# Edge-bias transposes get their own PSUM bank and semaphore, and the vector engine's per-tile steps are reordered

A Trainium2 kernel in raw Bass, reviewed for correctness before it was run.

## The reference

~~~python
import numpy as np
import jax
import jax.numpy as jnp
def _softmax(x, axis=-1):
    return jax.nn.softmax(x, axis=axis)
def _gelu(x):
    return jax.nn.gelu(x, approximate=True)
def _silu(x):
    return jax.nn.silu(x)
def _sigmoid(x):
    return jax.nn.sigmoid(x)
def _layernorm(x, axis=-1, eps=1e-05):
    m = jnp.mean(x, axis=axis, keepdims=True)
    v = jnp.var(x, axis=axis, keepdims=True)
    return (x - m) / jnp.sqrt(v + eps)
def _scatter_add(tgt, idx, src, axis=0):
    return tgt.at[idx].add(src)
def _segment_sum(src, seg, n):
    return jax.ops.segment_sum(src, seg, n)
kernel_name = 'mk_cond_seq_d1_seqx_r2_fe01f2'
def setup_inputs(seed: int=0):
    np.random.seed(seed)
    _w = jnp.asarray
    def _rec_inputs():
        import jax
        import jax.numpy as jnp
        _rk = jax.random.key(seed)
        x = 1.648e-05 + 1 * jax.random.normal(jax.random.fold_in(_rk, 1), (2, 2048, 512), jnp.float32)
        _lenS = 2048 - jax.random.randint(jax.random.fold_in(_rk, 7), (2,), 0, max(1, 2048 // 4) + 1, jnp.int32)
        _lenS2 = 2048 - jax.random.randint(jax.random.fold_in(_rk, 8), (2,), 0, max(1, 2048 // 4) + 1, jnp.int32)
        cond_1024 = 0.00191187 + 0.999416 * jax.random.normal(jax.random.fold_in(_rk, 11), (2, 512), jnp.float32)
        _validS = jnp.arange(2048)[None, :] < _lenS[:, None]
        _validS2 = jnp.arange(2048)[None, :] < _lenS2[:, None]
        _causal = jnp.tril(jnp.ones((2048, 2048), dtype=bool))
        mask_BxSxSx11_ik0 = jnp.where(jnp.ones((2, 2048, 2048, 11), dtype=bool), 0, 1).astype(jnp.int32)
        return (x, cond_1024, mask_BxSxSx11_ik0)
    x, cond_1024, mask_BxSxSx11_ik0 = _rec_inputs()
    def _L0_cond_setup():
        import jax, jax.numpy as jnp
        import numpy as np
        NONGT = 20
        H = 16
        NEG = -9000000000000000.0
        def _gat_attention(self_feat, cond_adj, label_bias, Wq, bq, Wk, bk, Wout, bout):
            B, N, F = self_feat.shape
            ng = min(NONGT, N)
            dh = F // H
            kv = self_feat[:, :ng]
            qh = (self_feat @ Wq.T + bq).reshape(B, N, H, dh)
            kh = (kv @ Wk.T + bk).reshape(B, ng, H, dh)
            aff = jnp.einsum('bnhd,bmhd->bnhm', qh, kh) * (1.0 / np.sqrt(dh))
            mask = cond_adj[:, :, None, :] > 0
            aff = jnp.where(mask, aff, NEG) + label_bias[:, :, None, :]
            w = jax.nn.softmax(aff, axis=-1)
            out_t = jnp.einsum('bnhm,bmf->bnhf', w, kv)
            out = jnp.einsum('bnhf,hgf->bnhg', out_t, Wout) + bout.reshape(H, F // H)
            return out.reshape(B, N, F)
        def _forward(v, q, adj, W_self, b_self, w_bias, b_bias, Wq, bq, Wk, bk, Wout, bout):
            adj_f = adj.astype(jnp.float32)
            exp_v = v
            row_zero = exp_v.sum(-1) == 0
            q_exp = jnp.where(row_zero[..., None], 0.0, q[:, None, :])
            vcq = jnp.concatenate([exp_v, q_exp], axis=-1)
            self_feat = vcq @ W_self.T + b_self
            output = self_feat
            for d in range(2):
                A = adj_f if d == 0 else jnp.swapaxes(adj_f, 1, 2)
                A = A[:, :, :NONGT, :]
                cond = A.sum(-1)
                vb = A @ w_bias + b_bias
                output = output + _gat_attention(self_feat, cond, vb, Wq[d], bq[d], Wk[d], bk[d], Wout[d], bout[d])
            rel = jax.nn.relu(output)
            return exp_v + rel
        key = jax.random.key(seed)
        ks = jax.random.split(key, 8)
        B, N, L, F, Q = (128, 36, 11, 512, 512)
        IN = F + Q
        s = 0.02
        return {'v': jax.random.normal(ks[0], (B, N, F), jnp.float32), 'q': jax.random.normal(ks[1], (B, Q), jnp.float32), 'adj': jax.random.randint(ks[2], (B, N, N, L), 0, 2, jnp.int32), 'W_self': jax.random.normal(ks[3], (F, IN), jnp.float32) * s, 'b_self': jnp.zeros((F,), jnp.float32), 'w_bias': jax.random.normal(ks[4], (L,), jnp.float32) * s, 'b_bias': jnp.zeros((), jnp.float32), 'Wq': jax.random.normal(ks[5], (2, F, F), jnp.float32) * s, 'bq': jnp.zeros((2, F), jnp.float32), 'Wk': jax.random.normal(ks[6], (2, F, F), jnp.float32) * s, 'bk': jnp.zeros((2, F), jnp.float32), 'Wout': jax.random.normal(ks[7], (2, H, F // H, F), jnp.float32) * s, 'bout': jnp.zeros((2, F), jnp.float32)}
    _L0_cond_all = _L0_cond_setup()
    _L0_cond_in = {k: v for k, v in _L0_cond_all.items() if k in ('W_self', 'b_self', 'w_bias', 'b_bias', 'Wq', 'bq', 'Wk', 'bk', 'Wout', 'bout')}
    del _L0_cond_all
    return {'x': x, 'cond_1024': cond_1024, 'mask_BxSxSx11_ik0': mask_BxSxSx11_ik0, 'L0_cond_W_self': _L0_cond_in['W_self'], 'L0_cond_b_self': _L0_cond_in['b_self'], 'L0_cond_w_bias': _L0_cond_in['w_bias'], 'L0_cond_b_bias': _L0_cond_in['b_bias'], 'L0_cond_Wq': _L0_cond_in['Wq'], 'L0_cond_bq': _L0_cond_in['bq'], 'L0_cond_Wk': _L0_cond_in['Wk'], 'L0_cond_bk': _L0_cond_in['bk'], 'L0_cond_Wout': _L0_cond_in['Wout'], 'L0_cond_bout': _L0_cond_in['bout']}
def reference(x, cond_1024, mask_BxSxSx11_ik0, L0_cond_W_self, L0_cond_b_self, L0_cond_w_bias, L0_cond_b_bias, L0_cond_Wq, L0_cond_bq, L0_cond_Wk, L0_cond_bk, L0_cond_Wout, L0_cond_bout):
    import jax
    import jax.numpy as jnp
    def _L0_cond_ref(v, q, adj, W_self, b_self, w_bias, b_bias, Wq, bq, Wk, bk, Wout, bout):
        import jax, jax.numpy as jnp
        import numpy as np
        NONGT = 20
        H = 16
        NEG = -9000000000000000.0
        def _gat_attention(self_feat, cond_adj, label_bias, Wq, bq, Wk, bk, Wout, bout):
            B, N, F = self_feat.shape
            ng = min(NONGT, N)
            dh = F // H
            kv = self_feat[:, :ng]
            qh = (self_feat @ Wq.T + bq).reshape(B, N, H, dh)
            kh = (kv @ Wk.T + bk).reshape(B, ng, H, dh)
            aff = jnp.einsum('bnhd,bmhd->bnhm', qh, kh) * (1.0 / np.sqrt(dh))
            mask = cond_adj[:, :, None, :] > 0
            aff = jnp.where(mask, aff, NEG) + label_bias[:, :, None, :]
            w = jax.nn.softmax(aff, axis=-1)
            out_t = jnp.einsum('bnhm,bmf->bnhf', w, kv)
            out = jnp.einsum('bnhf,hgf->bnhg', out_t, Wout) + bout.reshape(H, F // H)
            return out.reshape(B, N, F)
        def _forward(v, q, adj, W_self, b_self, w_bias, b_bias, Wq, bq, Wk, bk, Wout, bout):
            adj_f = adj.astype(jnp.float32)
            exp_v = v
            row_zero = exp_v.sum(-1) == 0
            q_exp = jnp.where(row_zero[..., None], 0.0, q[:, None, :])
            vcq = jnp.concatenate([exp_v, q_exp], axis=-1)
            self_feat = vcq @ W_self.T + b_self
            output = self_feat
            for d in range(2):
                A = adj_f if d == 0 else jnp.swapaxes(adj_f, 1, 2)
                A = A[:, :, :NONGT, :]
                cond = A.sum(-1)
                vb = A @ w_bias + b_bias
                output = output + _gat_attention(self_feat, cond, vb, Wq[d], bq[d], Wk[d], bk[d], Wout[d], bout[d])
            rel = jax.nn.relu(output)
            return exp_v + rel
        return _forward(v, q, adj, W_self, b_self, w_bias, b_bias, Wq, bq, Wk, bk, Wout, bout)
    x = _L0_cond_ref(x, cond_1024, mask_BxSxSx11_ik0, L0_cond_W_self, L0_cond_b_self, L0_cond_w_bias, L0_cond_b_bias, L0_cond_Wq, L0_cond_bq, L0_cond_Wk, L0_cond_bk, L0_cond_Wout, L0_cond_bout)
    return x
_drawn_inputs = setup_inputs
def setup_inputs(seed=0):
    import zlib
    import numpy as np
    out = dict(_drawn_inputs(seed))
    spreads = {'L0_cond_b_self': (0.0, 0.1),
     'L0_cond_bq': (0.0, 0.1),
     'L0_cond_bk': (0.0, 0.1),
     'L0_cond_bout': (0.0, 0.1)}
    factors = {}
    for name, (base, spread) in spreads.items():
        noise = np.random.default_rng([zlib.crc32(name.encode()), seed]).standard_normal(out[name].shape)
        drawn = base * np.exp(spread * noise) if base else spread * noise
        out[name] = jnp.asarray(drawn.astype(out[name].dtype))
    for name, factor in factors.items():
        out[name] = (out[name] * factor).astype(out[name].dtype)
    return out
~~~

## The kernel before

This version passed the check below.

~~~python
from contextlib import ExitStack
import concourse.bass as bass
from concourse import mybir
F32 = mybir.dt.float32
F32R = mybir.dt.float32r
I32 = mybir.dt.int32
ALU = mybir.AluOpType
ACT = mybir.ActivationFunctionType
AX_X = mybir.AxisListType.X
P = 128
B = 2
F = 512
H = 16
DH = F // H
NG = 20
ND = 2
L = 11
DM = ND * NG
HM = H * DM
HALF = HM // 2
KC = F // P
TPG = 4
HPG = 3
NB = (H + HPG - 1) // HPG
BK = HPG * DM
BF = HPG * DH
Z_ROW = BK
VB_Z = 2 * DM
VB_K = VB_Z + 4
NEG = -9000000000000000.0
HUGE = 3.0e38
SCALE = float(DH) ** -0.5
C_BSELF = 0
C_BQ = C_BSELF + KC
C_BK = C_BQ + ND * KC
C_Q = C_BK + ND * KC
C_WB = C_Q + KC * B
C_BB = C_WB + L
NCOLS = C_BB + 1
def build(nc, x, xT, x20, adj, wselfT, w1, wqT, wkT, woT, cols, bout, out):
    G = x.shape[0]
    GPB = G // B
    N20 = B * NG
    with ExitStack() as ctx:
        def sb(name, shape, dt=F32):
            return ctx.enter_context(nc.sbuf_tensor(name, shape, dt))
        def sem(name):
            return ctx.enter_context(nc.semaphore(name))
        def sems(name, n):
            return [sem(f"{name}{j}") for j in range(n)]
        wself_sb = sb("wself_sb", [P, 2 * KC, F])
        w1_sb = sb("w1_sb", [P, KC, F])
        wq_sb = sb("wq_sb", [P, ND, KC, F])
        wkwo_sb = sb("wkwo_sb", [P, ND, KC, F])
        cols_sb = sb("cols_sb", [P, NCOLS])
        ident = sb("ident", [P, P])
        ones = sb("ones", [P, P])
        x20_sb = sb("x20_sb", [N20, F])
        vcq = sb("vcq", [P, 2 * KC, N20 + B])
        z20 = sb("z20", [P, N20])
        s20T = sb("s20T", [P, KC, N20 + B + 1])
        keyblk = sb("keyblk", [P, ND * KC, B, 4, NG])
        qc = sb("qc", [P, ND * KC, B + 1])
        ws_hi = sb("ws_hi", [P, KC, F], F32R)
        ws_lo = sb("ws_lo", [P, KC, F], F32R)
        g_hi = sb("g_hi", [P, B, KC, HM], F32R)
        g_lo = sb("g_lo", [P, B, KC, HM], F32R)
        rep = sb("rep", [P, B, HM], F32R)
        rep_f = sb("rep_f", [P, HM])
        vblk = sb("vblk", [P, B, F])
        bout_sb = sb("bout_sb", [B + 1, ND, F])
        m_sb = sb("m_sb", [P, ND * KC, F])
        gc_hi = wq_sb[0:B + 1, 0, :, :].rearrange("p a b -> p (a b)")[:, 0:B * HM]\
            .rearrange("p (b n) -> p b n", b=B)
        gc_lo = wq_sb[0:B + 1, 1, :, :].rearrange("p a b -> p (a b)")[:, 0:B * HM]\
            .rearrange("p (b n) -> p b n", b=B)
        v_sb = w1_sb[0:N20, 0:ND, :]
        crow = w1_sb[0:B + 1, ND, :]
        m_flat = m_sb[:, :, :].rearrange("p a b -> p (a b)")
        logit = m_flat[:, 0:HM]
        expd = m_flat[:, HM:2 * HM]
        wT = m_flat[:, 2 * HM:2 * HM + NB * P]
        outb = m_flat[:, 2 * HM + NB * P:2 * HM + NB * P + 2 * F].rearrange("p (s n) -> p s n", s=2)
        xT_sb = sb("xT_sb", [P, TPG, KC, P])
        xh = sb("xh", [P, TPG, KC, P], F32R)
        xl = sb("xl", [P, TPG, KC, P], F32R)
        x_sb = sb("x_sb", [P, TPG, F])
        rowsum = sb("rowsum", [P, TPG])
        rs_junk = sb("rs_junk", [P, F])
        adj_sb = sb("adj_sb", [P, TPG, L, DM], I32)
        vb = sb("vb", [P, TPG, DM])
        cond = sb("cond", [P, TPG, DM])
        negvb = sb("negvb", [P, TPG, DM])
        cap_next = sb("cap_next", [P, TPG, DM])
        cap = sb("cap", [P, TPG, DM])
        vbn = sb("vbn", [P, TPG, P])
        vbT = sb("vbT", [P, 2, P], F32R)
        mx = sb("mx", [P, H * ND])
        den = sb("den", [P, H * ND])
        rden = sb("rden", [P, H * ND])
        w = sb("w", [P, NB, P])
        def ps(name, shape):
            return ctx.enter_context(nc.psum_tensor(name, shape, F32))
        lgP = ps("lgP", [P, 2, 512])
        outP = [ps("outP0", [P, 512]), ps("outP1", [P, 512])]
        trP = ps("trP", [P, 2, 512])
        auxP = [ps("auxP0", [P, 512]), ps("auxP1", [P, 512])]
        foldP = [lgP[:, 0, :], lgP[:, 1, :], outP[0][:, :], outP[1][:, :]]
        x20_in, cols_in, w1_in, bout_in = sem("x20_in"), sem("cols_in"), sem("w1_in"), sem("bout_in")
        wself_in = sems("wself_in", 2)
        wq_in, wk_in, wo_in = sems("wq_in", ND), sem("wk_in"), sem("wo_in")
        consts_ready, keyblk_zeroed, bout_zeroed = sem("consts_ready"), sem("keyblk_zeroed"), sem("bout_zeroed")
        vbn_set, w_set, vblk_zeroed = sem("vbn_set"), sem("w_set"), sem("vblk_zeroed")
        x20T_done, vcqx_ready, sum20_done, z20_ready, vcq_ready = (
            sem("x20T_done"), sem("vcqx_ready"), sem("sum20_done"), sem("z20_ready"), sem("vcq_ready"))
        s20_done, s20_ready = sem("s20_done"), sem("s20_ready")
        m_done, m_ready = sem("m_done"), sem("m_ready")
        k_done, key_ready, qc_done, qc_ready = sem("k_done"), sem("key_ready"), sem("qc_done"), sem("qc_ready")
        fold_done, fold_hi, fold_lo = sem("fold_done"), sem("fold_hi"), sem("fold_lo")
        v_done, v_ready, crow_done, crow_ready = sem("v_done"), sem("v_ready"), sem("crow_done"), sem("crow_ready")
        vblk_in, rep_in, rep_ready, rep_step = sem("vblk_in"), sem("rep_in"), sem("rep_ready"), sem("rep_step")
        ws_hi_ready, ws_lo_ready = sem("ws_hi_ready"), sem("ws_lo_ready")
        vb01_done, vb01_ready, vbT_ready = sem("vb01_done"), sem("vb01_ready"), sem("vbT_ready")
        xT_in, x_in = sems("xT_in", TPG), sems("x_in", TPG)
        adj_in, adj_used = sem("adj_in"), sem("adj_used")
        xh_ready, xl_ready, rowsum_ready, z_ready = sem("xh_ready"), sem("xl_ready"), sem("rowsum_ready"), sem("z_ready")
        vb_step, vb_ready, cap_ready = sem("vb_step"), sem("vb_ready"), sem("cap_ready")
        lg_done, self_done = sem("lg_done"), sems("self_done", TPG)
        masked, max_ready, shifted, exp_ready = sem("masked"), sem("max_ready"), sem("shifted"), sem("exp_ready")
        den_ready, rden_ready, w_ready = sem("den_ready"), sem("rden_ready"), sem("w_ready")
        tr_done, tr_copied = sem("tr_done"), sem("tr_copied")
        pv_done, fin_ready, stored = sem("pv_done"), sem("fin_ready"), sems("stored", 2)
        W_STEPS = 3
        TR_COPIES = 2
        VB_STEPS = L + 4
        def slot_of(i, k):
            return i + k // TPG, k % TPG
        def free(eng, s, n):
            if not (isinstance(n, int) and n <= 0):
                eng.wait_ge(s, n)
        block = ctx.enter_context(nc.Block())
        @block.sync
        def _(sp):
            sp.dma_start(x20_sb[:, :], x20).then_inc(x20_in, 16)
            sp.dma_start(cols_sb[:, :], cols).then_inc(cols_in, 16)
            for half in range(2):
                sp.dma_start(wself_sb[:, half * KC:(half + 1) * KC, :],
                             wselfT[half * F:(half + 1) * F, :].rearrange("(c p) n -> p c n", p=P))\
                    .then_inc(wself_in[half], 16)
            sp.dma_start(w1_sb[:, :, :], w1.rearrange("(c p) n -> p c n", p=P)).then_inc(w1_in, 16)
            for d in range(ND):
                sp.dma_start(wq_sb[:, d, :, :], wqT[d].rearrange("(c p) n -> p c n", p=P)).then_inc(wq_in[d], 16)
            for d in range(ND):
                sp.dma_start(wkwo_sb[:, d, :, :], wkT[d].rearrange("(c p) n -> p c n", p=P)).then_inc(wk_in, 16)
            sp.dma_start(adj_sb[:, :, :, :], adj[0]).then_inc(adj_in, 16)
            for k in range(2):
                sp.dma_start(xT_sb[:, k, :, :], xT[0, k]).then_inc(xT_in[k], 16)
                sp.dma_start(x_sb[:, k, :], x[0, k]).then_inc(x_in[k], 16)
            sp.wait_ge(bout_zeroed, 1)
            sp.dma_start(bout_sb[B:B + 1, :, :], bout).then_inc(bout_in, 16)
            sp.wait_ge(k_done, 1)
            for d in range(ND):
                sp.dma_start(wkwo_sb[:, d, :, :], woT[d].rearrange("(c p) n -> p c n", p=P)).then_inc(wo_in, 16)
            for k in range(2, TPG):
                sp.dma_start(xT_sb[:, k, :, :], xT[0, k]).then_inc(xT_in[k], 16)
                sp.dma_start(x_sb[:, k, :], x[0, k]).then_inc(x_in[k], 16)
            sp.wait_ge(fold_hi, KC * (KC + 1))
            sp.wait_ge(fold_lo, KC * (KC + 1))
            sp.wait_ge(rep_ready, 2)
            for b in range(B):
                for r, src in enumerate((gc_hi[b:b + 1, b, :], gc_lo[b:b + 1, b, :],
                                         gc_hi[B:B + 1, b, :], gc_lo[B:B + 1, b, :])):
                    sp.dma_start(rep[VB_Z + r:VB_Z + r + 1, b, :].bitcast(F32), src).then_inc(rep_in, 16)
            sp.wait_ge(v_ready, ND)
            sp.wait_ge(vblk_zeroed, 1)
            for b in range(B):
                for d in range(ND):
                    for j in range(HPG):
                        r = slice(j * DM + d * NG, j * DM + (d + 1) * NG)
                        sp.dma_start(vblk[r, b, :].rearrange("p (h n) -> p h n", n=DH)[:, j::HPG, :],
                                     v_sb[b * NG:(b + 1) * NG, d, :].rearrange("p (h n) -> p h n", n=DH)[:, j::HPG, :])\
                            .then_inc(vblk_in, 16)
            sp.wait_ge(crow_ready, 2)
            for b in range(B):
                sp.dma_start(vblk[Z_ROW:Z_ROW + 1, b, :], crow[b:b + 1, :]).then_inc(vblk_in, 16)
                sp.dma_start(vblk[Z_ROW + 1:Z_ROW + 2, b, :], crow[B:B + 1, :]).then_inc(vblk_in, 16)
            def turn(i, last):
                if not last:
                    sp.wait_ge(adj_used, i + 1)
                    sp.dma_start(adj_sb[:, :, :, :], adj[i + 1]).then_inc(adj_in, 16)
                for k in range(TPG):
                    if not last:
                        sp.wait_ge(xl_ready, TPG * i + k + 1)
                        sp.dma_start(xT_sb[:, k, :, :], xT[i + 1, k]).then_inc(xT_in[k], 16)
                    sp.wait_ge(fin_ready, TPG * i + k + 1)
                    sp.dma_start(out[i, k], outb[:, k % 2, :]).then_inc(stored[k % 2], 16)
                    if not last:
                        sp.dma_start(x_sb[:, k, :], x[i + 1, k]).then_inc(x_in[k], 16)
            turn(0, False)
            with sp.Fori(1, G - 1) as i:
                turn(i, False)
            turn(G - 1, True)
            for s in range(2):
                sp.wait_ge(stored[s], 16 * G * TPG // 2)
        @block.tensor
        def _(pe):
            def mm(o, a, b, start, stop):
                return nc.tensor.matmul(o, a, b, start=start, stop=stop, skip_group_check=True)
            pe.wait_ge(x20_in, 16)
            pe.wait_ge(consts_ready, 3)
            for c in range(KC):
                last = nc.tensor.transpose(auxP[0][:, c * N20:(c + 1) * N20], x20_sb[:, c * P:(c + 1) * P],
                                           ident[0:N20, 0:N20])
            last.then_inc(x20T_done, 1)
            pe.wait_ge(vcqx_ready, 2)
            for c in range(KC):
                last = mm(auxP[1][:, 0:N20], ones[:, :], vcq[:, c, 0:N20], c == 0, c == KC - 1)
            last.then_inc(sum20_done, 1)
            pe.wait_ge(vcq_ready, 2)
            pe.wait_ge(wself_in[0], 16)
            pe.wait_ge(wself_in[1], 16)
            for f in range(KC):
                for c in range(2 * KC):
                    last = mm(trP[:, 0, f * 64:f * 64 + N20 + B], wself_sb[:, c, f * P:(f + 1) * P],
                              vcq[:, c, :], c == 0, c == 2 * KC - 1)
            last.then_inc(s20_done, 1)
            pe.wait_ge(w1_in, 16)
            for d in range(ND):
                pe.wait_ge(wq_in[d], 16)
                for c in range(KC):
                    n = d * KC + c
                    if n >= 4:
                        pe.wait_ge(m_ready, n - 3)
                    for f in range(KC):
                        last = mm(foldP[n % 4], wq_sb[:, d, f, c * P:(c + 1) * P], w1_sb[:, f, :], f == 0, f == KC - 1)
                    last.then_inc(m_done, 1)
            pe.wait_ge(s20_ready, 3)
            pe.wait_ge(wk_in, 16 * ND)
            for d in range(ND):
                for c in range(KC):
                    n = d * KC + c
                    for f in range(KC):
                        last = mm(trP[:, 1, n * N20:(n + 1) * N20], wkwo_sb[:, d, f, c * P:(c + 1) * P],
                                  s20T[:, f, 0:N20], f == 0, f == KC - 1)
            last.then_inc(k_done, 1)
            for d in range(ND):
                for c in range(KC):
                    n = d * KC + c
                    for f in range(KC):
                        last = mm(auxP[0][:, n * 4:n * 4 + B + 1], wq_sb[:, d, f, c * P:(c + 1) * P],
                                  s20T[:, f, N20:N20 + B + 1], f == 0, f == KC - 1)
            last.then_inc(qc_done, 1)
            for f in range(KC):
                last = nc.tensor.transpose(auxP[1][0:B + 1, f * P:(f + 1) * P], s20T[:, f, N20:N20 + B + 1], ident[:, :])
            last.then_inc(crow_done, 1)
            pe.wait_ge(m_ready, ND * KC)
            pe.wait_ge(key_ready, 4)
            pe.wait_ge(qc_ready, 2)
            n = 0
            for c in range(KC):
                for ic in range(KC + 1):
                    if n >= 4:
                        pe.wait_ge(fold_hi, n - 3)
                        pe.wait_ge(fold_lo, n - 3)
                    for d in range(ND):
                        if ic < KC:
                            o, a = foldP[n % 4], m_sb[:, d * KC + c, ic * P:(ic + 1) * P]
                        else:
                            o, a = foldP[n % 4][0:B + 1], qc[:, d * KC + c, :]
                        o = o[:, 0:B * 4 * DM].rearrange("p (b h n) -> p b h n", b=B, h=4)[:, :, :, d * NG:(d + 1) * NG]
                        last = mm(o, a, keyblk[:, d * KC + c, :, :, :], d == 0, d == 1)
                    last.then_inc(fold_done, 1)
                    n += 1
            pe.wait_ge(wo_in, 16 * ND)
            pe.wait_ge(crow_ready, 2)
            for d in range(ND):
                for f in range(KC):
                    last = mm(auxP[d][0:N20, :], s20T[:, f, 0:N20], wkwo_sb[:, d, f, :], f == 0, f == KC - 1)
                last.then_inc(v_done, 1)
            pe.wait_ge(vb_ready, 1)
            pe.wait_ge(z_ready, 2)
            for k in range(2):
                last = nc.tensor.transpose(trP[:, 1, k * P:(k + 1) * P], vbn[:, k, :], ident[:, :])
            last.then_inc(vb01_done, 1)
            def logits(i, k, b, first=False):
                t = TPG * i + k
                pe.wait_ge(xh_ready, t + 1)
                pe.wait_ge(xl_ready, t + 1)
                free(pe, masked, t)
                if not first:
                    free(pe, vbT_ready, t - 1)
                s = k % TPG
                for c in range(KC):
                    for a, g in ((xh, g_hi), (xh, g_lo), (xl, g_hi)):
                        for h in range(2):
                            mm(lgP[:, h, 0:HALF], a[:, s, c, :], g[:, b, c, h * HALF:(h + 1) * HALF],
                               c == 0 and a is xh and g is g_hi, False)
                for h in range(2):
                    last = mm(lgP[:, h, 0:HALF], vbT[0:VB_K, k % 2, :], rep[0:VB_K, b, h * HALF:(h + 1) * HALF],
                              False, True)
                last.then_inc(lg_done, 1)
            def self_rows(i, k, first=False):
                t = TPG * i + k
                if not first:
                    free(pe, fin_ready, t - 1)
                s = k % TPG
                for c in range(KC):
                    for a, g in ((xh, ws_hi), (xh, ws_lo), (xl, ws_hi)):
                        last = mm(outP[k % 2][:, :], a[:, s, c, :], g[:, c, :],
                                  c == 0 and a is xh and g is ws_hi, False)
                last.then_inc(self_done[s], 1)
            def turned(i, k, ahead, end):
                t = TPG * i + k
                pe.wait_ge(w_ready, W_STEPS * t + W_STEPS)
                free(pe, tr_copied, TR_COPIES * t)
                if not end:
                    free(pe, vbT_ready, t)
                for e in range(NB):
                    last = nc.tensor.transpose(trP[:, e // 4, (e % 4) * P:(e % 4 + 1) * P], w[:, e, :], ident[:, :])
                if ahead:
                    i2, s2 = slot_of(i, k + 2)
                    pe.wait_ge(vb_ready, i2 + 1)
                    pe.wait_ge(z_ready, t + 3)
                    last = nc.tensor.transpose(trP[:, 1, 2 * P:3 * P], vbn[:, s2, :], ident[:, :])
                last.then_inc(tr_done, 1)
            def values(i, k, b):
                t = TPG * i + k
                pe.wait_ge(tr_copied, TR_COPIES * t + TR_COPIES)
                for e in range(NB):
                    n = min(BF, F - e * BF)
                    last = mm(outP[k % 2][:, e * BF:e * BF + n], wT[:, e * P:(e + 1) * P],
                              vblk[:, b, e * BF:e * BF + n], False, e == NB - 1)
                last.then_inc(pv_done, 1)
            pe.wait_ge(ws_hi_ready, 1)
            pe.wait_ge(ws_lo_ready, 1)
            pe.wait_ge(fold_hi, KC * (KC + 1))
            pe.wait_ge(fold_lo, KC * (KC + 1))
            pe.wait_ge(rep_in, 16 * 4 * B)
            pe.wait_ge(vb01_ready, 1)
            logits(0, 0, 0, first=True)
            self_rows(0, 0, first=True)
            pe.wait_ge(vblk_in, 16 * (B * ND * HPG + 2 * B))
            def turn(i, last):
                b = i // GPB
                for k in range(TPG):
                    more = not (last and k == TPG - 1)
                    if more:
                        i1, _ = slot_of(i, k + 1)
                        logits_next = (i, k + 1) if k + 1 < TPG else (i + 1, 0)
                        logits(*logits_next, logits_next[0] // GPB)
                    turned(i, k, not (last and k >= TPG - 2), last and k == TPG - 1)
                    if more:
                        self_rows(*logits_next)
                    values(i, k, b)
            turn(0, False)
            with pe.Fori(1, G - 1) as i:
                turn(i, False)
            turn(G - 1, True)
        @block.scalar
        def _(act):
            def split_hi(i, k):
                i2, s = slot_of(i, k)
                act.wait_ge(xT_in[s], 16 * i2 + 16)
                free(act, self_done[s], i2)
                nc.scalar.activation(xh[:, s, :, :], xT_sb[:, s, :, :], ACT.Copy).then_inc(xh_ready, 1)
                act.wait_ge(x_in[s], 16 * i2 + 16)
                free(act, rowsum_ready, TPG * i + k)
                nc.scalar.activation(rs_junk[:, :], x_sb[:, s, :], ACT.Copy,
                                     accum_out=rowsum[:, s:s + 1]).then_inc(rowsum_ready, 1)
            act.wait_ge(wself_in[0], 16)
            nc.scalar.activation(ws_hi[:, :, :], wself_sb[:, 0:KC, :], ACT.Copy).then_inc(ws_hi_ready, 1)
            for n in range(ND * KC):
                act.wait_ge(m_done, n + 1)
                nc.scalar.activation(m_sb[:, n, :], foldP[n % 4], ACT.Copy).then_inc(m_ready, 1)
            split_hi(0, 0)
            split_hi(0, 1)
            n = 0
            for c in range(KC):
                for ic in range(KC + 1):
                    act.wait_ge(fold_done, n + 1)
                    if ic < KC:
                        o, a = g_hi[:, :, ic, :], foldP[n % 4]
                    else:
                        o, a = gc_hi, foldP[n % 4][0:B + 1]
                    nc.scalar.activation(o[:, :, c * 4 * DM:(c + 1) * 4 * DM].bitcast(F32R),
                                         a[:, 0:B * 4 * DM].rearrange("p (b n) -> p b n", b=B),
                                         ACT.Copy, scale=SCALE).then_inc(fold_hi, 1)
                    n += 1
            for d in range(ND):
                act.wait_ge(v_done, d + 1)
                nc.scalar.activation(v_sb[:, d, :], auxP[d][0:N20, :], ACT.Copy).then_inc(v_ready, 1)
            act.wait_ge(vb01_done, 1)
            nc.scalar.activation(vbT[:, :, :], trP[:, 1, 0:2 * P].rearrange("p (s n) -> p s n", s=2), ACT.Copy)\
                .then_inc(vb01_ready, 1)
            def turn(i, last):
                for k in range(TPG):
                    t = TPG * i + k
                    ahead = not (last and k >= TPG - 2)
                    if ahead:
                        split_hi(i, k + 2)
                    act.wait_ge(shifted, t + 1)
                    free(act, w_ready, W_STEPS * t)
                    nc.scalar.activation(expd, logit, ACT.Exp).then_inc(exp_ready, 1)
                    act.wait_ge(tr_done, t + 1)
                    free(act, pv_done, t)
                    nc.scalar.activation(wT[:, 0:4 * P], trP[:, 0, :], ACT.Copy).then_inc(tr_copied, 1)
                    nc.scalar.activation(wT[:, 4 * P:NB * P], trP[:, 1, 0:2 * P], ACT.Copy).then_inc(tr_copied, 1)
                    if ahead:
                        act.wait_ge(lg_done, t + 1)
                        nc.scalar.activation(vbT[:, k % 2, :], trP[:, 1, 2 * P:3 * P], ACT.Copy)\
                            .then_inc(vbT_ready, 1)
            turn(0, False)
            with act.Fori(1, G - 1) as i:
                turn(i, False)
            turn(G - 1, True)
        @block.vector
        def _(dve):
            nc.vector.memset(vcq[:, 0:KC, N20:N20 + B], 0.0).then_inc(vcqx_ready, 1)
            nc.vector.memset(keyblk[:, :, :, :, :], 0.0).then_inc(keyblk_zeroed, 1)
            dve.wait_ge(x20T_done, 1)
            nc.vector.tensor_copy(vcq[:, 0:KC, 0:N20], auxP[0][:, 0:KC * N20].rearrange("p (c n) -> p c n", c=KC))\
                .then_inc(vcqx_ready, 1)
            dve.wait_ge(sum20_done, 1)
            nc.vector.tensor_scalar(z20[:, :], auxP[1][:, 0:N20], 0.0, None, ALU.not_equal).then_inc(z20_ready, 1)
            dve.wait_ge(cols_in, 16)
            q_cols = cols_sb[:, C_Q:C_Q + KC * B].rearrange("p (c b) -> p c b", b=B)
            dve.wait_ge(z20_ready, 1)
            nc.vector.tensor_tensor(
                vcq[:, KC:2 * KC, 0:N20].rearrange("p c (b m) -> p c b m", b=B),
                z20[:, :].rearrange("p (b m) -> p b m", b=B).unsqueeze(1).to_broadcast([P, KC, B, NG]),
                q_cols.unsqueeze(3).to_broadcast([P, KC, B, NG]), ALU.mult).then_inc(vcq_ready, 1)
            nc.vector.tensor_copy(vcq[:, KC:2 * KC, N20:N20 + B], q_cols).then_inc(vcq_ready, 1)
            dve.wait_ge(ws_hi_ready, 1)
            nc.vector.tensor_tensor(ws_lo[:, :, :], wself_sb[:, 0:KC, :], ws_hi[:, :, :].bitcast(F32), ALU.subtract)\
                .then_inc(ws_lo_ready, 1)
            b_self = cols_sb[:, C_BSELF:C_BSELF + KC]
            dve.wait_ge(s20_done, 1)
            s20P = trP[:, 0, 0:KC * 64].rearrange("p (c n) -> p c n", c=KC)
            nc.vector.tensor_tensor(s20T[:, :, 0:N20], s20P[:, :, 0:N20],
                                    b_self.unsqueeze(2).to_broadcast([P, KC, N20]), ALU.add).then_inc(s20_ready, 1)
            nc.vector.tensor_copy(s20T[:, :, N20:N20 + B], s20P[:, :, N20:N20 + B]).then_inc(s20_ready, 1)
            nc.vector.tensor_copy(s20T[:, :, N20 + B:N20 + B + 1], b_self.unsqueeze(2)).then_inc(s20_ready, 1)
            adj_l = [adj_sb[:, :, j, :] for j in range(L)]
            w_bias = [cols_sb[:, C_WB + j:C_WB + j + 1] for j in range(L)]
            def link(ins, i, step):
                ins.then_inc(vb_step, 1)
                dve.wait_ge(vb_step, VB_STEPS * i + step)
            def edge_bias(i, part):
                if part == 0:
                    dve.wait_ge(adj_in, 16 * i + 16)
                    link(nc.vector.tensor_scalar(vb[:, :, :], adj_l[0], w_bias[0], cols_sb[:, C_BB:C_BB + 1],
                                                 ALU.mult, ALU.add), i, 1)
                for j in (range(1, 6) if part == 0 else range(6, L)):
                    link(nc.vector.scalar_tensor_tensor(vb[:, :, :], adj_l[j], w_bias[j], vb[:, :, :],
                                                        ALU.mult, ALU.add), i, j + 1)
            def edge_rows(i):
                link(nc.vector.tensor_copy(vbn[:, :, 0:DM].bitcast(F32R), vb[:, :, :]), i, L + 1)
                nc.vector.tensor_tensor(vbn[:, :, DM:2 * DM].bitcast(F32R), vb[:, :, :], vbn[:, :, 0:DM],
                                        ALU.subtract).then_inc(vb_ready, 1)
            def edge_cap(i):
                ins = nc.vector.tensor_reduce(cond[:, :, :], adj_sb[:, :, :, :].rearrange("p t l m -> p t m l"),
                                              AX_X, ALU.add)
                link(ins, i, L + 2)
                link(nc.vector.tensor_scalar(cap_next[:, :, :], cond[:, :, :], 0.0, HUGE, ALU.is_gt, ALU.mult), i, L + 3)
                nc.vector.tensor_scalar(negvb[:, :, :], vb[:, :, :], NEG, None, ALU.add).then_inc(adj_used, 1)
            def edge_cap_in(i):
                dve.wait_ge(adj_used, i + 1)
                link(nc.vector.tensor_tensor(negvb[:, :, :], negvb[:, :, :], cap_next[:, :, :], ALU.add), i, L + 4)
                nc.vector.tensor_copy(cap[:, :, :], negvb[:, :, :]).then_inc(cap_ready, 1)
            def row_flags(i, k):
                i2, s = slot_of(i, k)
                dve.wait_ge(rowsum_ready, TPG * i + k + 1)
                nc.vector.tensor_scalar(vbn[:, s, VB_Z:VB_Z + 2], rowsum[:, s:s + 1].to_broadcast([P, 2]),
                                        0.0, None, ALU.not_equal).then_inc(z_ready, 1)
            def shift(i, k):
                t = TPG * i + k
                dve.wait_ge(lg_done, t + 1)
                dve.wait_ge(cap_ready, i + 1)
                nc.vector.tensor_tensor(
                    logit.rearrange("p (a h n) -> p a h n", a=2, n=DM),
                    lgP[:, :, 0:HALF].rearrange("p a (h n) -> p a h n", n=DM),
                    cap[:, k, :].unsqueeze(1).unsqueeze(1).to_broadcast([P, 2, H // 2, DM]),
                    ALU.min).then_inc(masked, 1)
                dve.wait_ge(masked, t + 1)
                soft = logit.rearrange("p (g m) -> p g m", m=NG)
                nc.vector.tensor_reduce(mx[:, :], soft, AX_X, ALU.max).then_inc(max_ready, 1)
                dve.wait_ge(max_ready, t + 1)
                nc.vector.tensor_tensor(soft, soft, mx[:, :].unsqueeze(2).to_broadcast([P, H * ND, NG]),
                                        ALU.subtract).then_inc(shifted, 1)
            def weigh(i, k):
                t = TPG * i + k
                dve.wait_ge(exp_ready, t + 1)
                nc.vector.tensor_reduce(den[:, :], expd.rearrange("p (g m) -> p g m", m=NG), AX_X, ALU.add)\
                    .then_inc(den_ready, 1)
                dve.wait_ge(den_ready, t + 1)
                nc.vector.reciprocal(rden[:, :], den[:, :]).then_inc(rden_ready, 1)
                dve.wait_ge(rden_ready, t + 1)
                free(dve, tr_done, t)
                full = (NB - 1) * BK
                nf = full // NG
                nc.vector.tensor_tensor(
                    w[:, 0:NB - 1, 0:BK].rearrange("p e (g m) -> p e g m", m=NG),
                    expd[:, 0:full].rearrange("p (e g m) -> p e g m", e=NB - 1, m=NG),
                    rden[:, 0:nf].rearrange("p (e g) -> p e g", e=NB - 1).unsqueeze(3)
                    .to_broadcast([P, NB - 1, BK // NG, NG]), ALU.mult).then_inc(w_ready, 1)
                nc.vector.tensor_tensor(
                    w[:, NB - 1, 0:HM - full].rearrange("p (g m) -> p g m", m=NG),
                    expd[:, full:HM].rearrange("p (g m) -> p g m", m=NG),
                    rden[:, nf:].unsqueeze(2).to_broadcast([P, H * ND - nf, NG]), ALU.mult).then_inc(w_ready, 1)
                nc.vector.tensor_scalar(w[:, :, Z_ROW:Z_ROW + 1], rowsum[:, k:k + 1].unsqueeze(1)
                                        .to_broadcast([P, NB, 1]), 0.0, None, ALU.not_equal).then_inc(w_ready, 1)
            def finish(i, k):
                t = TPG * i + k
                dve.wait_ge(pv_done, t + 1)
                dve.wait_ge(x_in[k], 16 * i + 16)
                free(dve, stored[k % 2], 16 * (2 * i + k // 2))
                nc.vector.scalar_tensor_tensor(outb[:, k % 2, :], outP[k % 2][:, :], 0.0, x_sb[:, k, :],
                                               ALU.max, ALU.add).then_inc(fin_ready, 1)
            edge_bias(0, 0)
            edge_bias(0, 1)
            dve.wait_ge(vbn_set, 2)
            edge_rows(0)
            edge_cap(0)
            edge_cap_in(0)
            b_k = cols_sb[:, C_BK:C_BK + ND * KC]
            kP = trP[:, 1, 0:ND * KC * N20].rearrange("p (c b m) -> p c b m", b=B, m=NG)
            dve.wait_ge(k_done, 1)
            dve.wait_ge(keyblk_zeroed, 1)
            for h in range(4):
                r = slice(h * DH, (h + 1) * DH)
                nc.vector.tensor_tensor(keyblk[r, :, :, h, :], kP[r],
                                        b_k[r].unsqueeze(2).unsqueeze(2).to_broadcast([DH, ND * KC, B, NG]),
                                        ALU.add).then_inc(key_ready, 1)
            dve.wait_ge(qc_done, 1)
            qcP = auxP[0][:, 0:ND * KC * 4].rearrange("p (c n) -> p c n", n=4)
            nc.vector.tensor_copy(qc[:, :, 0:B], qcP[:, :, 0:B]).then_inc(qc_ready, 1)
            nc.vector.tensor_tensor(qc[:, :, B:B + 1], qcP[:, :, B:B + 1],
                                    cols_sb[:, C_BQ:C_BQ + ND * KC].unsqueeze(2), ALU.add).then_inc(qc_ready, 1)
            dve.wait_ge(crow_done, 1)
            dve.wait_ge(bout_in, 16)
            nc.vector.tensor_tensor(crow, auxP[1][0:B + 1, :], bout_sb[:, 0, :], ALU.add).then_inc(crow_ready, 1)
            dve.wait_ge(crow_ready, 1)
            nc.vector.tensor_tensor(crow, crow, bout_sb[:, 1, :], ALU.add).then_inc(crow_ready, 1)
            row_flags(0, 0)
            row_flags(0, 1)
            n = 0
            for c in range(KC):
                for ic in range(KC + 1):
                    dve.wait_ge(fold_hi, n + 1)
                    if ic < KC:
                        o, hi, a = g_lo[:, :, ic, :], g_hi[:, :, ic, :], foldP[n % 4]
                    else:
                        o, hi, a = gc_lo, gc_hi, foldP[n % 4][0:B + 1]
                    s = slice(c * 4 * DM, (c + 1) * 4 * DM)
                    nc.vector.scalar_tensor_tensor(o[:, :, s].bitcast(F32R),
                                                   a[:, 0:B * 4 * DM].rearrange("p (b n) -> p b n", b=B),
                                                   SCALE, hi[:, :, s].bitcast(F32), ALU.mult, ALU.subtract)\
                        .then_inc(fold_lo, 1)
                    n += 1
            shift(0, 0)
            dve.wait_ge(w_set, 2)
            weigh(0, 0)
            def turn(i, last):
                for k in range(TPG):
                    more = not (last and k == TPG - 1)
                    if k == TPG - 1 and not last:
                        edge_cap_in(i + 1)
                    if more:
                        shift(*((i, k + 1) if k + 1 < TPG else (i + 1, 0)))
                    if not (last and k >= TPG - 2):
                        row_flags(i, k + 2)
                    finish(i, k)
                    if not last and k == 1:
                        edge_bias(i + 1, 1)
                        edge_rows(i + 1)
                    if more:
                        weigh(*((i, k + 1) if k + 1 < TPG else (i + 1, 0)))
                    if not last and k == 0:
                        edge_bias(i + 1, 0)
                    if not last and k == 2:
                        edge_cap(i + 1)
            turn(0, False)
            with dve.Fori(1, G - 1) as i:
                turn(i, False)
            turn(G - 1, True)
        @block.gpsimd
        def _(pool):
            nc.gpsimd.memset(ident[:, :], 0.0).then_inc(consts_ready, 1)
            nc.gpsimd.memset(ones[:, :], 1.0).then_inc(consts_ready, 1)
            pool.wait_ge(consts_ready, 1)
            nc.gpsimd.affine_select(out=ident[:, :], in_=ident[:, :], compare_op=ALU.not_equal, fill=1.0, base=0,
                                    pattern=[[-1, P]], channel_multiplier=1).then_inc(consts_ready, 1)
            nc.gpsimd.memset(bout_sb[:, :, :], 0.0).then_inc(bout_zeroed, 1)
            nc.gpsimd.memset(vbn[:, :, VB_Z:VB_K], 1.0).then_inc(vbn_set, 1)
            nc.gpsimd.memset(vbn[:, :, VB_K:P], 0.0).then_inc(vbn_set, 1)
            nc.gpsimd.memset(rep_f[:, :], 0.0).then_inc(rep_step, 1)
            for part in range(2):
                pool.wait_ge(rep_step, part + 1)
                nc.gpsimd.affine_select(out=rep_f[:, :], in_=rep_f[:, :], compare_op=ALU.not_equal, fill=1.0,
                                        base=-part * DM, pattern=[[0, H], [-1, DM]], channel_multiplier=1)\
                    .then_inc(rep_step, 1)
            pool.wait_ge(rep_step, 3)
            for b in range(B):
                nc.gpsimd.tensor_copy(rep[:, b, :], rep_f[:, :]).then_inc(rep_ready, 1)
            nc.gpsimd.memset(vblk[:, :, :], 0.0).then_inc(vblk_zeroed, 1)
            nc.gpsimd.memset(w[:, :, :], 0.0).then_inc(w_set, 1)
            pool.wait_ge(w_set, 1)
            nc.gpsimd.memset(w[:, :, Z_ROW + 1:Z_ROW + 2], 1.0).then_inc(w_set, 1)
            def split_lo(i, k):
                i2, s = slot_of(i, k)
                pool.wait_ge(xh_ready, TPG * i + k + 1)
                free(pool, self_done[s], i2)
                nc.gpsimd.tensor_tensor(xl[:, s, :, :], xT_sb[:, s, :, :], xh[:, s, :, :].bitcast(F32),
                                        ALU.subtract).then_inc(xl_ready, 1)
            split_lo(0, 0)
            split_lo(0, 1)
            def turn(i, last):
                for k in range(TPG):
                    if not (last and k >= TPG - 2):
                        split_lo(i, k + 2)
            turn(0, False)
            with pool.Fori(1, G - 1) as i:
                turn(i, False)
            turn(G - 1, True)
        return nc
def kernel(**inputs):
    import numpy as np
    import concourse.bacc as bacc
    from concourse.bass_utils import run_bass_kernel_spmd
    def arr(name):
        return np.asarray(inputs[name])
    x = arr("x")
    adj = arr("mask_BxSxSx11_ik0")
    pre = "L0_cond_"
    n = x.shape[1]
    groups = B * n // (P * TPG)
    x_t = x.reshape(groups, TPG, P, F)
    xT = x_t.reshape(groups, TPG, P, KC, P).transpose(0, 1, 4, 3, 2)
    a0 = adj[:, :, :NG, :].transpose(0, 1, 3, 2)
    a1 = adj[:, :NG, :, :].transpose(0, 2, 3, 1)
    a = np.concatenate([a0, a1], axis=3).reshape(groups, TPG, P, L, DM).transpose(0, 2, 1, 3, 4)
    def columns(v):
        return v.reshape(-1, P).T
    cols = np.concatenate([
        columns(arr(pre + "b_self")), columns(arr(pre + "bq")), columns(arr(pre + "bk")),
        arr("cond_1024").reshape(B, KC, P).transpose(2, 1, 0).reshape(P, KC * B),
        np.broadcast_to(arr(pre + "w_bias"), (P, L)), np.broadcast_to(arr(pre + "b_bias"), (P, 1))], axis=1)
    w_self = arr(pre + "W_self")
    arrays = {
        "x": x_t, "xT": xT, "x20": x[:, :NG].reshape(B * NG, F), "adj": a,
        "wselfT": w_self.T, "w1": w_self[:, :F],
        "wqT": arr(pre + "Wq").transpose(0, 2, 1), "wkT": arr(pre + "Wk").transpose(0, 2, 1),
        "woT": arr(pre + "Wout").reshape(ND, F, F).transpose(0, 2, 1),
        "cols": cols, "bout": arr(pre + "bout").reshape(1, ND, F),
    }
    arrays = {k: np.ascontiguousarray(v) for k, v in arrays.items()}
    nc = bacc.Bacc("TRN2", target_bir_lowering=False, num_devices=1)
    aps = {k: nc.dram_tensor(f"in_{k}", v.shape, mybir.dt.from_np(v.dtype), kind="ExternalInput").ap()
           for k, v in arrays.items()}
    out = nc.dram_tensor("out", x_t.shape, F32, kind="ExternalOutput").ap()
    build(nc, *(aps[k] for k in arrays), out)
    r = run_bass_kernel_spmd(nc, [{f"in_{k}": v for k, v in arrays.items()}], core_ids=[0])
    return r.results[0]["out"].reshape(B, n, F)
~~~

## The change

The transpose of the edge-bias rows `vbn` for the tile two ahead no longer shares the `trP` bank and the `tr_done` signal with the weight transposes. It goes to `auxP[0]`, which is idle after setup, and signals through a new semaphore `vbtr_done`, so `turned` no longer has a wait of its own for `vbT` to be evacuated. On the vector engine the next tile's softmax weights and the edge work come before `finish`, so TensorE receives its next `w` earlier. `edge_rows` moves to `k == 2` and waits explicitly until the last old row block has been transposed.

~~~diff
--- before.py
+++ after.py
@@ -120,8 +120,9 @@
         v_done, v_ready, crow_done, crow_ready = sem("v_done"), sem("v_ready"), sem("crow_done"), sem("crow_ready")
         vblk_in, rep_in, rep_ready, rep_step = sem("vblk_in"), sem("rep_in"), sem("rep_ready"), sem("rep_step")
         ws_hi_ready, ws_lo_ready = sem("ws_hi_ready"), sem("ws_lo_ready")
         vb01_done, vb01_ready, vbT_ready = sem("vb01_done"), sem("vb01_ready"), sem("vbT_ready")
+        vbtr_done = sem("vbtr_done")
         xT_in, x_in = sems("xT_in", TPG), sems("x_in", TPG)
         adj_in, adj_used = sem("adj_in"), sem("adj_used")
         xh_ready, xl_ready, rowsum_ready, z_ready = sem("xh_ready"), sem("xl_ready"), sem("rowsum_ready"), sem("z_ready")
         vb_step, vb_ready, cap_ready = sem("vb_step"), sem("vb_ready"), sem("cap_ready")
@@ -308,22 +309,22 @@
                     for a, g in ((xh, ws_hi), (xh, ws_lo), (xl, ws_hi)):
                         last = mm(outP[k % 2][:, :], a[:, s, c, :], g[:, c, :],
                                   c == 0 and a is xh and g is ws_hi, False)
                 last.then_inc(self_done[s], 1)
-            def turned(i, k, ahead, end):
+            def turned(i, k):
                 t = TPG * i + k
                 pe.wait_ge(w_ready, W_STEPS * t + W_STEPS)
                 free(pe, tr_copied, TR_COPIES * t)
-                if not end:
-                    free(pe, vbT_ready, t)
                 for e in range(NB):
                     last = nc.tensor.transpose(trP[:, e // 4, (e % 4) * P:(e % 4 + 1) * P], w[:, e, :], ident[:, :])
-                if ahead:
-                    i2, s2 = slot_of(i, k + 2)
-                    pe.wait_ge(vb_ready, i2 + 1)
-                    pe.wait_ge(z_ready, t + 3)
-                    last = nc.tensor.transpose(trP[:, 1, 2 * P:3 * P], vbn[:, s2, :], ident[:, :])
                 last.then_inc(tr_done, 1)
+            def turned_vb(i, k):
+                t = TPG * i + k
+                i2, s2 = slot_of(i, k)
+                free(pe, vbT_ready, t - 2)
+                pe.wait_ge(vb_ready, i2 + 1)
+                pe.wait_ge(z_ready, t + 1)
+                nc.tensor.transpose(auxP[0][:, 0:P], vbn[:, s2, :], ident[:, :]).then_inc(vbtr_done, 1)
             def values(i, k, b):
                 t = TPG * i + k
                 pe.wait_ge(tr_copied, TR_COPIES * t + TR_COPIES)
                 for e in range(NB):
@@ -347,11 +348,13 @@
                     if more:
                         i1, _ = slot_of(i, k + 1)
                         logits_next = (i, k + 1) if k + 1 < TPG else (i + 1, 0)
                         logits(*logits_next, logits_next[0] // GPB)
-                    turned(i, k, not (last and k >= TPG - 2), last and k == TPG - 1)
+                    turned(i, k)
                     if more:
                         self_rows(*logits_next)
+                    if not (last and k >= TPG - 2):
+                        turned_vb(i, k + 2)
                     values(i, k, b)
             turn(0, False)
             with pe.Fori(1, G - 1) as i:
                 turn(i, False)
@@ -405,11 +408,11 @@
                     free(act, pv_done, t)
                     nc.scalar.activation(wT[:, 0:4 * P], trP[:, 0, :], ACT.Copy).then_inc(tr_copied, 1)
                     nc.scalar.activation(wT[:, 4 * P:NB * P], trP[:, 1, 0:2 * P], ACT.Copy).then_inc(tr_copied, 1)
                     if ahead:
+                        act.wait_ge(vbtr_done, t + 1)
                         act.wait_ge(lg_done, t + 1)
-                        nc.scalar.activation(vbT[:, k % 2, :], trP[:, 1, 2 * P:3 * P], ACT.Copy)\
-                            .then_inc(vbT_ready, 1)
+                        nc.scalar.activation(vbT[:, k % 2, :], auxP[0][:, 0:P], ACT.Copy).then_inc(vbT_ready, 1)
             turn(0, False)
             with act.Fori(1, G - 1) as i:
                 turn(i, False)
             turn(G - 1, True)
@@ -565,21 +568,23 @@
                     more = not (last and k == TPG - 1)
                     if k == TPG - 1 and not last:
                         edge_cap_in(i + 1)
                     if more:
-                        shift(*((i, k + 1) if k + 1 < TPG else (i + 1, 0)))
+                        i1, k1 = (i, k + 1) if k + 1 < TPG else (i + 1, 0)
+                        shift(i1, k1)
                     if not (last and k >= TPG - 2):
                         row_flags(i, k + 2)
-                    finish(i, k)
+                    if not last and k == 0:
+                        edge_bias(i + 1, 0)
                     if not last and k == 1:
                         edge_bias(i + 1, 1)
+                    if not last and k == 2:
+                        dve.wait_ge(vbtr_done, TPG * i + 2)
                         edge_rows(i + 1)
+                        edge_cap(i + 1)
                     if more:
-                        weigh(*((i, k + 1) if k + 1 < TPG else (i + 1, 0)))
-                    if not last and k == 0:
-                        edge_bias(i + 1, 0)
-                    if not last and k == 2:
-                        edge_cap(i + 1)
+                        weigh(i1, k1)
+                    finish(i, k)
             turn(0, False)
             with dve.Fori(1, G - 1) as i:
                 turn(i, False)
             turn(G - 1, True)
~~~

## The check

The check is the build for the chip, then a run in the instruction-level simulator with its race detector on. The run must end, and the outputs must be finite and agree with the reference within bounds. The ways it can end:

A. it passes
B. a data race: two accesses to the same memory (SBUF, PSUM or DRAM) that nothing orders, a PSUM bank conflict among them
C. a semaphore race: a wait that different increments can meet, or an increment or clear that is not ordered with a wait and can change what the wait sees
D. deadlock or hang: instructions wait on each other for ever, whether the build finds the cycle, the simulator stops, or the run times out
E. NaN or inf turns up in an output or on the way
F. wrong values: finite, but they differ from the reference by more than the check allows
G. a read of memory that was never written or still holds another tile's data, or an access out of bounds
H. the build refuses the kernel: no space, an operand or instruction that the hardware rules do not allow, or a check of the builder such as low-precision accumulation
I. the chip stops the program with an error

## The review, before the run

There are G = 8 groups of 4 tiles. Write t = 4i+k for the tile of the current step; the look-ahead tile is t+2.

**vbn, the riskiest buffer.** It has one copy, and `edge_rows(i+1)` overwrites columns 0:2*DM of all four slots. Previously `finish(i, 1)` came first and ordered that write after the slot-3 transpose; that guard has moved. The replacement is `dve.wait_ge(vbtr_done, TPG * i + 2)`. `turned_vb` runs once per step, so the count is 4i when turn i starts and 4i+2 after step k=1. That step transposes (i, 3), the last old slot. Slots 0 and 1 were transposed earlier on the same in-order engine. The next reader, (i+1, 0), waits for `vb_ready` i+2 and for `z_ready`. `row_flags` touches only the flag columns of one slot, and its previous reader lies behind an earlier `pv_done`. Safe.

**auxP[0].** Its setup users are the x20 transposes, `qcP` and the V rows. VectorE's read is closed by `qc_ready`. ScalarE's read is closed by `v_ready`, then the `vblk_in` DMAs, which PE awaits before `turn(0)`. In the loop PE writes it after `free(pe, vbT_ready, t - 2)`. With t as the look-ahead tile, this waits for the copy from the preceding step. ScalarE reads it after `vbtr_done` t+1. No bank conflict remains.

**trP.** The only reads left in the loop are the two `wT` copies, and `tr_copied` 2t gates the next write. Dropping the `vbT_ready` wait from `turned` is therefore sound. `tr_done` now follows the sixth weight transpose, which is all that `wT` and the reuse of `w` need.

**vbT.** ScalarE writes parity k%2 after `lg_done` t+1, so logits(t) has read it. logits(t+2) waits for `vbT_ready` t+1. Safe.

**Deadlock, the place that deserves the least trust.** `weigh(t+1)` now precedes `finish(t)`.
- `weigh(t+1)` needs exp(t+1), so ScalarE must finish step t, including `vbtr_done` t+1.
- That needs `self_rows(t+1)`, which asks only for `fin_ready` t, given by `finish(t-1)` in the previous step.
- The same `turned_vb` needs `z_ready` t+3, from `row_flags(t+2)` earlier in this step. At k=2 it also needs `edge_rows(i+1)`, which precedes `weigh`.
- ScalarE's step t+1 first runs `split_hi` for tile t+3. Its x load needs `fin_ready` (t+3)-4+1 = t. That is exact, and available.
- `edge_bias(i+1, 0)` needs `adj[i+1]`. The sync engine issues it at the start of turn i, after `fin_ready` 4i and `adj_used` i+1, both from turn i-1.
- The `vbtr_done` 4i+2 wait needs PE step 4i+1, which needs `fin_ready` 4i+1 from the end of step 4i.

No cycle.

**Counts at the end.** In the last turn steps 2 and 3 skip the look-ahead on PE, ScalarE and VectorE alike. `vbtr_done` and `vbT_ready` both end at 30; logits(31) waits for 30. `turned(31)` waits for `w_ready` 96, and `weigh(31)` supplies it in step 30.

**Vector chain.** The `vb_step` order is still bias 1 to 11, rows 12, cap 13 and 14, cap_in 15, and 15 per group matches `VB_STEPS`. `edge_cap_in(i+1)` at k=3 follows `edge_cap` at k=2. `cap` is overwritten only after `shift(i, 3)`, whose read completed at `masked`. `vb` is rewritten only after `adj_used` was awaited.

**Other reuse.** `outP[k%2]` is rewritten by `self_rows(t+2)` only after `fin_ready` t+1. `logit` and `expd` are still held by `exp_ready` and `w_ready`. `x_sb` reloads follow `fin_ready`, and `outb` follows `stored`.

**Shapes and numerics.** The transpose is a full 128x128 fp32 block into an fp32 bank, and `vbT` is rounded to float32r as before. The dropped `trP` columns are never read. One extra semaphore and no new storage are used.

Chances: A 93%, B 2%, C 1%, D 2%, E 0.4%, F 0.7%, G 0.4%, H 0.4%, I 0.1%.

Forecast: A.

## The result

The version passed the check.

## An earlier try

An earlier version of this change failed with a data race:

~~~text
RaceCondition: Single-core race (core 0)
WRITE(vbn) without proper synchronization with prior op READ(vbn) which is PE instruction #324, but this WRITE is only synchronized with PE instructions through #305.
Prior Instruction I-619 :  PE Matmult wait:S[z_ready]>=4 out=[dt.float32@auxP0_set:[[512, 128], [1, 128]]] in=[dt.float32@ident_set:[[128, 128], [1, 128]], dt.float32@vbn_set+384:[[512, 128], [1, 128]]] start_tensor_calc=True stop_tensor_calc=True is_transpose=True tile_size=(128, 128) tile_position=(0, 0)  update:S[vbtr_done]++1
Current Instruction I-1914 : DVE TensorCopy wait:S[vb_step]>=26 out=[dt.float32r@vbn_set:[[512, 128], [128, 4], [1, 40]]] in=[dt.float32@vb_set:[[160, 128], [1, 160]]]  update:S[vb_step]++1
~~~

From that version to this one:

~~~diff
--- before.py
+++ after.py
@@ -577,8 +577,9 @@
                         edge_bias(i + 1, 0)
                     if not last and k == 1:
                         edge_bias(i + 1, 1)
+                    if not last and k == 2:
+                        dve.wait_ge(vbtr_done, TPG * i + 2)
                         edge_rows(i + 1)
-                    if not last and k == 2:
                         edge_cap(i + 1)
                     if more:
                         weigh(i1, k1)
~~~

## Which parts matter

Each of these was run through the same check:

- the change without its part at lines 409 to 411 (from `act.wait_ge(lg_done, t + 1)`) of the kernel before: read memory that it had not written, or went out of bounds ("RuntimeError: Attempt to read data for psum tensor trP (id: 4) accessed memory that's partially uninitialized")

## Why

The count t is 4i+k for the current step, as in the review.

**vbn.** This is the buffer on which an earlier try failed. `vbn` has one copy, and `edge_rows(i+1)` overwrites the bias columns of all four slots.

In the earlier try, `edge_rows` ran at `k == 1` with `finish` already moved behind `weigh`. The reported write waits for `vb_step` 26, which is 15·1+11, so it is `edge_rows(1)` in turn 0. The unfinished read waits for `z_ready` 4 and starts at `vbn_set+384`, which is slot 3, so it is `turned_vb(0, 3)`, issued in step k=1.

By then VectorE had passed `shift(0, 2)`, which awaits `lg_done` 3. TensorE issues `logits(0, 2)` before `turned_vb(0, 3)` in that step, so `lg_done` 3 did not cover the transpose. The report says the same: synchronized through #305, while the read is #324.

The passing version moves `edge_rows` to `k == 2` and adds `dve.wait_ge(vbtr_done, TPG * i + 2)`. Each full turn adds four to `vbtr_done`, and steps k=0 and k=1 add the transposes of slots 2 and 3, so 4i+2 is exact. A wait for 4i+1 would cover slot 2 but not slot 3.

The move also puts `finish(i, 1)` ahead of `edge_rows` again. It waits for `pv_done` 4i+2, which `values(i, 1)` gives after `turned_vb(i, 3)` on TensorE. The wait is therefore probably redundant. The two edits were made together, and neither was run alone.

**The ScalarE read.** The copy into `vbT` must follow the transpose to its new place. With that part left out, ScalarE still read `trP[:, 1, 2 * P:3 * P]`, and the simulator stopped on a partially uninitialized read of `trP`.

The numbers fit. The key products fill columns 0:320 of that bank (eight blocks of `N20` = 40), and the weight and setup transposes fill 0:256. Columns 320:384 are never written once the look-ahead transpose is gone. In the passing version nothing reads 256:384 in the loop, so the `vbT_ready` wait in `turned` could go.

**auxP[0].** It holds one block. With t now the look-ahead tile, `free(pe, vbT_ready, t - 2)` lets TensorE write only after the previous copy, and `act.wait_ge(vbtr_done, t + 1)`, where t is ScalarE's current tile, holds the next copy until the transpose is done. Two other counts, neither run:
- With `t - 3` this wait alone would not cover the previous copy, but `logits` for tile c+1, earlier in TensorE's step c, already awaits `vbT_ready` c, so by the code the order would still hold.
- With `t`, TensorE at step c would wait for the copy of step c+1. That copy waits for `vbtr_done` c+2, from TensorE's own later step c+1. That is a deadlock.

**weigh before finish.** On VectorE, `weigh(t+1)` now stands ahead of `finish(t)`. It waits for the exp of tile t+1. Ahead of that exp, ScalarE runs `split_hi` for tile t+3, whose `x_sb` load follows `fin_ready` t. `finish(t-1)` gives that at the end of the step before. `self_rows(t+1)` also asks for `fin_ready` t. Neither has a step to spare: with `finish` one step later, both would wait behind the `weigh` that needs them (not run).

**adj.** `edge_bias(i+1, 0)` now runs before `finish(i, 0)`. Its load is issued at the start of the sync engine's turn i, which needs `fin_ready` 4i from the last step of turn i-1. That step is already behind VectorE.

**Not settled.** No run isolates the dropped `vbT_ready` wait, the `auxP[0]` guards or the new order of `finish`. Their safety rests on the code and on the one passing run.

## On a chip

No chip run is shown. The Trainium skill's PSUM page says that two engines on one bank and quadrant at the same time raise an error and can corrupt data; by the code, TensorE and ScalarE alternate on `auxP[0]` through `vbtr_done` and `vbT_ready`, so none is expected. Nothing shown measures whether the new order is faster.

## The review in hindsight

The forecast of A was right. The step closest to the earlier try's fault was the count on `vbn`: "the count is 4i when turn i starts and 4i+2 after step k=1. That step transposes (i, 3), the last old slot." The earlier try raced on exactly that pair, the slot-3 transpose against `edge_rows`, so putting this buffer first was the right order of risk.

One statement there is loose. The review says that `finish(i, 1)` "ordered that write", that "that guard has moved", and that the new wait is "the replacement". With `edge_rows` at `k == 2`, `finish(i, 1)` still precedes it in VectorE's code, at the end of step k=1, and its `pv_done` 4i+2 still covers `turned_vb(i, 3)`. The guard was lost only while `edge_rows` stood at `k == 1`. The conclusion does not change, but the write has more than one ordering: `shift(i, 3)`, also ahead of it at `k == 2`, awaits `lg_done` 4i+4, which `logits(i, 3)` gives after `turned_vb(i, 3)`.

The remark that "the dropped `trP` columns are never read" holds for this version's loop; in setup VectorE reads 256:320 of them as part of `kP`. The run without the ScalarE part shows what happens when they are.

## What to carry to other kernels

When a step is moved past another on one engine, list every wait inside the moved step and ask which later writes relied on it without naming it; here the `pv_done` wait in `finish` had also protected `vbn`, and the earlier try raced once `edge_rows` ran ahead of it. When a result moves to another PSUM bank, move its reader and its semaphore with it, since a reader left behind can read columns that nobody writes any more. For a one-copy buffer, check that the awaited count covers the last reader, not just an earlier instruction of the same step.
